# Rework of the first phase of project_inputs: layer-norm split between VectorE and ScalarE per token tile, packed hi/lo router projection, and unrolled interleaving of transposes with the first two weight blocks

A Trainium2 kernel in raw Bass, reviewed for correctness before it was run.

## The reference

~~~python
import numpy as np
import jax
import jax.numpy as jnp
def _softmax(x, axis=-1):
    return jax.nn.softmax(x, axis=axis)
def _gelu(x):
    return jax.nn.gelu(x, approximate=True)
def _silu(x):
    return jax.nn.silu(x)
def _sigmoid(x):
    return jax.nn.sigmoid(x)
def _layernorm(x, axis=-1, eps=1e-05):
    m = jnp.mean(x, axis=axis, keepdims=True)
    v = jnp.var(x, axis=axis, keepdims=True)
    return (x - m) / jnp.sqrt(v + eps)
def _scatter_add(tgt, idx, src, axis=0):
    return tgt.at[idx].add(src)
def _segment_sum(src, seg, n):
    return jax.ops.segment_sum(src, seg, n)
kernel_name = 'mk_prb_d1_jaxref_r4_80b870'
def setup_inputs(seed: int=0):
    np.random.seed(seed)
    _w = jnp.asarray
    def _L0_attn_setup():
        import jax, jax.numpy as jnp
        import numpy as np
        HEADS = 32
        key = jax.random.key(seed)
        ks = jax.random.split(key, 5)
        H = 1024
        B, S = (2, 512)
        w_scale = 1.0 / np.sqrt(H)
        return {'x': jax.random.normal(ks[0], (B, S, H), dtype=jnp.float32), 'attn_qkvw': jax.random.normal(ks[1], (H, 3 * H), dtype=jnp.float32) * w_scale, 'attn_qkvb': jax.random.normal(ks[2], (3 * H,), dtype=jnp.float32) * 0.02, 'attn_ow': jax.random.normal(ks[3], (H, H), dtype=jnp.float32) * w_scale, 'attn_ob': jax.random.normal(ks[4], (H,), dtype=jnp.float32) * 0.02}
    _L0_attn_in = _L0_attn_setup()
    def _L0_ffn_setup():
        import jax, jax.numpy as jnp
        import numpy as np
        IN_F = 1024
        OUT_F = 1024
        RANK = 8
        NUM_EXPERTS = 64
        TOP_K = 16
        ROUTER_DIM = 16
        ALPHA = 32
        SCALING = ALPHA / TOP_K
        BOTTLENECK = NUM_EXPERTS * RANK
        key = jax.random.key(seed)
        ks = jax.random.split(key, 5)
        x = jax.random.normal(ks[0], (4, 1024, IN_F), dtype=jnp.float32)
        bound_a = float(np.sqrt(6.0 / IN_F))
        A_w = jax.random.uniform(ks[1], (BOTTLENECK, IN_F), jnp.float32, -bound_a, bound_a)
        B_w = jax.random.normal(ks[2], (OUT_F, BOTTLENECK), dtype=jnp.float32) * 0.02
        Wq_w = jax.random.normal(ks[3], (ROUTER_DIM, IN_F), dtype=jnp.float32) * 0.02
        keys = jax.random.normal(ks[4], (NUM_EXPERTS, ROUTER_DIM), dtype=jnp.float32) * 0.01
        return {'x': x, 'A_w': A_w, 'B_w': B_w, 'Wq_w': Wq_w, 'keys': keys}
    _L0_ffn_in = _L0_ffn_setup()
    _d = {'L0_attn_x': _L0_attn_in['x'], 'L0_attn_attn_qkvw': _L0_attn_in['attn_qkvw'], 'L0_attn_attn_qkvb': _L0_attn_in['attn_qkvb'], 'L0_attn_attn_ow': _L0_attn_in['attn_ow'], 'L0_attn_attn_ob': _L0_attn_in['attn_ob'], 'L0_ffn_A_w': _L0_ffn_in['A_w'], 'L0_ffn_B_w': _L0_ffn_in['B_w'], 'L0_ffn_Wq_w': _L0_ffn_in['Wq_w'], 'L0_ffn_keys': _L0_ffn_in['keys']}
    _x0 = _d['L0_attn_x']
    _d['L0_attn_x'] = jax.random.normal(jax.random.fold_in(jax.random.key(seed), 1), (1, 2048, 1024), dtype=_x0.dtype)
    del _x0
    return _d
def reference(L0_attn_x, L0_attn_attn_qkvw, L0_attn_attn_qkvb, L0_attn_attn_ow, L0_attn_attn_ob, L0_ffn_A_w, L0_ffn_B_w, L0_ffn_Wq_w, L0_ffn_keys):
    def _L0_attn_ref(x, attn_qkvw, attn_qkvb, attn_ow, attn_ob):
        import jax, jax.numpy as jnp
        import numpy as np
        HEADS = 32
        B, S, H = x.shape
        hd = H // HEADS
        scale = 1.0 / np.sqrt(hd)
        qkv = x @ attn_qkvw + attn_qkvb
        qkv = qkv.reshape(B, S, 3, HEADS, hd)
        q = jnp.transpose(qkv[:, :, 0], (0, 2, 1, 3))
        k = jnp.transpose(qkv[:, :, 1], (0, 2, 1, 3))
        v = jnp.transpose(qkv[:, :, 2], (0, 2, 1, 3))
        scores = jnp.einsum('bhqd,bhkd->bhqk', q, k) * scale
        probs = jax.nn.softmax(scores, axis=-1)
        ctx = jnp.einsum('bhqk,bhkd->bhqd', probs, v)
        ctx = jnp.transpose(ctx, (0, 2, 1, 3)).reshape(B, S, H)
        return ctx @ attn_ow + attn_ob
    def _L0_ffn_ref(x, A_w, B_w, Wq_w, keys):
        import jax, jax.numpy as jnp
        import numpy as np
        IN_F = 1024
        OUT_F = 1024
        RANK = 8
        NUM_EXPERTS = 64
        TOP_K = 16
        ROUTER_DIM = 16
        ALPHA = 32
        SCALING = ALPHA / TOP_K
        BOTTLENECK = NUM_EXPERTS * RANK
        q = jnp.einsum('bsd,rd->bsr', x, Wq_w)
        scores = jnp.einsum('bsr,er->bse', q, keys)
        top_vals, top_idx = jax.lax.top_k(scores, TOP_K)
        top_w = jax.nn.softmax(top_vals, axis=-1)
        gate = jnp.sum(jax.nn.one_hot(top_idx, NUM_EXPERTS, dtype=top_w.dtype) * top_w[..., None], axis=-2)
        z = jnp.einsum('bsd,nd->bsn', x, A_w)
        z = z.reshape(*z.shape[:-1], NUM_EXPERTS, RANK)
        z_gated = (z * gate[..., None]).reshape(*z.shape[:-2], BOTTLENECK)
        out = jnp.einsum('bsn,on->bso', z_gated, B_w) * SCALING
        return out
    x = L0_attn_x
    xn = _layernorm(x, axis=-1)
    x = x + _L0_attn_ref(xn, L0_attn_attn_qkvw, L0_attn_attn_qkvb, L0_attn_attn_ow, L0_attn_attn_ob) + _L0_ffn_ref(xn, L0_ffn_A_w, L0_ffn_B_w, L0_ffn_Wq_w, L0_ffn_keys)
    return x
_drawn_inputs = setup_inputs
def setup_inputs(seed=0):
    import zlib
    import numpy as np
    out = dict(_drawn_inputs(seed))
    spreads = {}
    factors = {'L0_attn_attn_qkvb': 2.833, 'L0_attn_attn_ob': 2.885}
    for name, (base, spread) in spreads.items():
        noise = np.random.default_rng([zlib.crc32(name.encode()), seed]).standard_normal(out[name].shape)
        drawn = base * np.exp(spread * noise) if base else spread * noise
        out[name] = jnp.asarray(drawn.astype(out[name].dtype))
    for name, factor in factors.items():
        out[name] = (out[name] * factor).astype(out[name].dtype)
    return out
~~~

## The kernel before

This version passed the check below.

Parts that the change does not touch are left out, as marked.

~~~python
from contextlib import ExitStack
import concourse.bass as bass
from concourse import mybir
F32 = mybir.dt.float32
F32R = mybir.dt.float32r
ALU = mybir.AluOpType
ACT = mybir.ActivationFunctionType
AX_X = mybir.AxisListType.X
P = 128
T = 2048
D = 1024
HEADS = 32
HD = D // HEADS
SCALE = HD ** -0.5
EPS = 1e-5
KT = D // P
TT = T // P
NQ = 512
QB = T // NQ
CHUNK = NQ // P
EXPERTS = 64
RANK = 8
BOTTLENECK = EXPERTS * RANK
ROUTER = 16
SCALING = 2.0
LOWEST = -3.0e38
ROUTER_BLOCK = 0
QK_BLOCKS = 2 * D // P
Z_BLOCKS = BOTTLENECK // P
Z0 = 1 + QK_BLOCKS
BLOCKS = Z0 + Z_BLOCKS
WROW = KT * P + 1
WSLOT = (KT * P // HD + 1) * HD
V_TILES = 8
V_GROUPS = (D // NQ) * (TT // V_TILES)
V_STEPS = V_GROUPS * KT
V_SLOTS = 4
PACK = 3 * HD
BASE_TILE = 0
CHAIN_TILES = [3, 6, 9, 12, 14]
POOL_TILES = [1, 2, 4, 5, 7, 8, 10, 11, 13, 15]
POOL_ORDER = [2, 3, 4, 5, 6, 7, 8, 9, 10, 11, 12, 13, 15, 14]
LAST_CHAIN_TILES = [3, 6, 9]
LAST_POOL_TILES = [1, 2, 4, 5, 7, 8, 10]
LAST_POOL_ORDER = [2, 3, 4, 5, 6, 7, 8, 9, 10]
LAST_ONES_TILES = [11, 12, 13, 14, 15]
LAST = HEADS - 1
SLOTS = 3
RING = 8
LEAD = 4
TRANSPOSED_AT = TT - LEAD + 1
WIDE_FROM = (HEADS - 2, TT - LEAD)
SUMS_AT, RECIPROCAL_AT = 6, 9
OUT_KT = KT + Z_BLOCKS
READY_KT = OUT_KT - 1
FIRST_KT = 4
EARLY = 6
def wait(eng, sem, value):
    if isinstance(value, int) and value <= 0:
        return
    eng.wait_ge(sem, value)
def project_inputs(nc, x, wcat, wv, vb, keys_t, qk_scr, v_scr, gate_scr, cz_scr, ehi, qk0, part_max0):
    with ExitStack() as ctx:
        def sb(name, shape, dt=F32):
            return ctx.enter_context(nc.sbuf_tensor(name, shape, dt))
        def sem(name):
            return ctx.enter_context(nc.semaphore(name))
        xhi = sb("xhi", [P, KT, T], F32R)
        xlo = sb("xlo", [P, KT, T], F32R)
        wraw = sb("wraw", [P, 2, WSLOT])
        whi = sb("whi", [P, 2, KT * P], F32R)
        wlo = sb("wlo", [P, 2, KT * P], F32R)
        elo = sb("elo", [P, 2, T])
        stage = sb("stage", [P, 2 * T])
        ident = sb("ident", [P, P])
        keys = sb("keys", [ROUTER, EXPERTS])
        vbias = sb("vbias", [P, D])
        stats = sb("stats", [P, CHUNK, 2, 6])
        mv = sb("mv", [P, CHUNK, 2])
        std = sb("std", [P, CHUNK, 2])
        top = sb("top", [P, TT, 16])
        gsum = sb("gsum", [P, TT, 2])
        row_max0 = sb("first_row_max", [P, TT])
        neg_max0 = sb("first_neg_max", [TT, P])
        ps = ctx.enter_context(nc.psum_tensor("ps_a", [P, 8, NQ], F32))
        ps_flat = ps[:, :, :].rearrange("p b n -> p (b n)")
        x_in = stage[:, :].rearrange("p (s d) -> p s d", s=CHUNK)
        xn = ehi[:, :, :].rearrange("p u (v d) -> p (u v) d", v=2)
        qr_t = elo[0:ROUTER, 1, :]
        sc_flat = stage[:, T:T + TT * EXPERTS]
        sc = sc_flat.rearrange("p (t e) -> p t e", e=EXPERTS)
        left_flat = stage[:, T + TT * EXPERTS:T + 2 * TT * EXPERTS]
        left = left_flat.rearrange("p (t e) -> p t e", e=EXPERTS)
        gate_t = stage[0:EXPERTS, 0:T]
        gates = stage[:, :].rearrange("p (u t) -> p u t", u=2)
        x_loaded = [sem(f"x_loaded{i}") for i in range(CHUNK)]
        ident_done = sem("ident_done")
        keys_loaded = sem("keys_loaded")
        stats_done = sem("stats_done")
        stats_seen = sem("stats_seen")
        mean_done = sem("mean_done")
        var_ready = sem("var_ready")
        std_ready = sem("std_ready")
        rstd_done = sem("rstd_done")
        xn_ready = sem("xn_ready")
        xt_ready = sem("xt_ready")
        xhi_done = sem("xhi_done")
        xlo_done = sem("xlo_done")
        w_loaded = [sem("w_loaded0"), sem("w_loaded1")]
        whi_done = sem("whi_done")
        wlo_done = sem("wlo_done")
        mm_ready = sem("mm_ready")
        hi_done = sem("hi_done")
        lo_done = sem("lo_done")
# ... lines 115 to 147 left out
        def v_step(n):
            return (KT - 1 + V_TILES) * (n // KT) + (n % KT + 1 if n % KT < KT - 1 else KT - 1 + V_TILES)
        def v_tile(g, j):
            return (KT - 1 + V_TILES) * g + KT + j
        def v_place(g):
            return divmod(g, TT // V_TILES)
        QK_STORED = 32 * QK_BLOCKS // 2
        V_STORED = 16 * V_GROUPS
        v_out = elo[:, :, :].rearrange("p u (v d) -> p (u v) d", v=CHUNK)
        def transposed(t):
            u = t % 2
            return ps[:, 4 + 2 * u:6 + 2 * u, :].rearrange("p b (k n) -> p (b k) n", n=P)
        def pair(i):
            return [(u, 2 * i + u + 1) for u in range(2)]
        qp0, kp0 = (qk0[:, u, :] for u in range(2))
        def maxima0(q):
            return [divmod(n, QB) for n in range(5 * (q - 2), min(5 * (q - 1), QB * TT))] if q >= 2 else []
        def bank0(t, b):
            return 4 + (QB * t + b) % 4
        block = ctx.enter_context(nc.Block())
        @block.sync
        def _(sp):
            def load_w(blk, slot):
                sp.dma_start(wraw[:, slot, 0:WROW], wcat[bass.ds(blk, 1), :, :].rearrange("a p n -> (a p) n")) \
                    .then_inc(w_loaded[slot], 16)
            def load_gates(b, u):
                for r in range(RANK):
                    sp.dma_start(gates[r::RANK, u, :], gate_scr[16 * b:16 * b + 16, :]) \
                        .then_inc(gates_loaded[u], 16)
            def store_qk(blk, u):
                row = (blk - 1) * P
                for part, ev in ((0, ehi), (1, elo)):
                    sp.dma_start(qk_scr[part, bass.ds(row, P), :], ev[:, u, :]).then_inc(stored[u], 16)
            for t in range(CHUNK):
                sp.dma_start(x_in[:, t, :], x[t * P:(t + 1) * P, :]).then_inc(x_loaded[t], 16)
            load_w(0, 0)
            load_w(1, 1)
            sp.dma_start(keys[:, :], keys_t).then_inc(keys_loaded, 16)
            sp.dma_start(vbias[:, :], vb.partition_broadcast(P)).then_inc(vbias_loaded, 16)
            with sp.Fori(1, QB) as c:
                for t in range(CHUNK):
                    sp.wait_ge(xn_ready, CHUNK * c + t - CHUNK + 1)
                    sp.dma_start(x_in[:, t, :], x[bass.ds((CHUNK * c + t) * P, P), :]).then_inc(x_loaded[t], 16)
            sp.wait_ge(wlo_done, 1)
            load_w(2, 0)
            def after_qk(i):
                for u, blk in pair(i):
                    sp.wait_ge(lo_done, quarter(blk, 3))
                    store_qk(blk, u)
                    load_w(blk + 2, (u + 1) % 2)
# ... lines 198 to 206 left out
            def store_v(q):
                half, g = v_place(q // 2)
                t = V_TILES * g + CHUNK * (q % 2)
                sp.wait_ge(v_taken, CHUNK * (q + 1))
                sp.dma_start(v_scr[t * P:(t + CHUNK) * P, half * NQ:(half + 1) * NQ].rearrange("(j p) c -> p j c", p=P),
                             v_out[:, CHUNK * (q % 2):CHUNK * (q % 2 + 1), :]).then_inc(stored[q % 2], 16)
            for u, blk in pair(QK_BLOCKS // 2 - 1):
                sp.wait_ge(lo_done, quarter(blk, 3))
                store_qk(blk, u)
                for n in range(2 * u, 2 * u + 2):
# ... lines 217 to 239 left out
            for b in range(Z_BLOCKS):
                blk, u = Z0 + b, b % 2
                sp.wait_ge(lo_done, quarter(blk, 3))
                for half in range(2):
                    c = slice(half * T // 2, (half + 1) * T // 2)
                    sp.dma_start(cz_scr[b * P:(b + 1) * P, c], elo[:, u, c]).then_inc(stored[u], 16)
                if blk + 2 < BLOCKS:
                    load_w(blk + 2, (u + 1) % 2)
# ... lines 248 to 254 left out
        def _(pool):
            pool.memset(ident[:, :], 0.0).then_inc(ident_done, 1)
            pool.wait_ge(ident_done, 1)
            pool.affine_select(out=ident[:, :], in_=ident[:, :], compare_op=ALU.not_equal, fill=1.0,
                               base=0, pattern=[[-1, P]], channel_multiplier=1).then_inc(ident_done, 1)
            def split(blk, slot):
                pool.wait_ge(whi_done, blk + 1)
                pool.tensor_tensor(wlo[:, slot, :], wraw[:, slot, 0:KT * P], whi[:, slot, :].bitcast(F32),
                                   ALU.subtract).then_inc(wlo_done, 1)
            split(0, 0)
            with pool.Fori(0, QK_BLOCKS // 2) as i:
                for u, blk in pair(i):
                    split(blk, (u + 1) % 2)
            for n in range(V_STEPS):
                pool.wait_ge(vhi_done, n + 1)
                pool.tensor_tensor(v_slot(wlo, n), v_slot(wraw, n), v_slot(whi, n).bitcast(F32), ALU.subtract) \
                    .then_inc(vlo_done, 1)
            for blk in range(Z0, BLOCKS):
                split(blk, blk % 2)
            pool.wait_ge(wlo_done, BLOCKS)
            pool.wait_ge(stored[1], QK_STORED)
            pool.memset(kp0[PACK:PACK + 1, :].bitcast(F32), 1.0).then_inc(ones0_done, 1)
            pool.wait_ge(ones0_done, 1)
        @block.tensor
        def _(pe):
            pe.wait_ge(ident_done, 2)
            def transpose_x(c, half):
                for t in (2 * half, 2 * half + 1):
                    n = CHUNK * c + t
                    pe.wait_ge(xn_ready, n + 1)
                    wait(pe, xlo_done, n - 1)
                    for k in range(KT):
                        last = pe.transpose(ps[:, 4 + 2 * (t % 2) + k // 4, (k % 4) * P:(k % 4 + 1) * P],
                                            xn[:, t, k * P:(k + 1) * P], ident[:, :])
                    last.then_inc(xt_ready, 1)
            def project(slot, nb):
                n = 0
                tk = bass.ds(nb * NQ, NQ)
                for k in range(KT):
                    wk = slice(k * P, (k + 1) * P)
                    for w, xx in ((whi, xhi), (whi, xlo), (wlo, xhi)):
                        last = pe.matmul(ps_flat[:, tk], w[:, slot, wk], xx[:, k, tk],
                                         start=(n == 0), stop=(n == 3 * KT - 1))
                        n += 1
                last.then_inc(mm_ready, 1)
            def qk_block(u, blk):
                pe.wait_ge(wlo_done, blk + 1)
                for nb in range(QB):
                    wait(pe, lo_done, quarter(blk - 1, nb))
                    project((u + 1) % 2, nb)
            def first_block(blk, c):
                pe.wait_ge(wlo_done, blk + 1)
                if blk == 0:
                    pe.wait_ge(xhi_done, CHUNK * (c + 1))
                    pe.wait_ge(xlo_done, CHUNK * (c + 1))
                else:
                    pe.wait_ge(lo_done, c + 1)
                project(blk, c)
            for half in range(2):
                transpose_x(0, half)
            with pe.Fori(1, QB) as c:
                for blk in range(2):
                    transpose_x(c, blk)
                    first_block(blk, c - 1)
            for blk in range(2):
                first_block(blk, QB - 1)
            pe.wait_ge(lo_done, quarter(0, 3))
            pe.wait_ge(keys_loaded, 16)
            for t in range(TT):
                last = pe.matmul(ps[:, 6 + t // 8, (t % 8) * EXPERTS:(t % 8 + 1) * EXPERTS],
                                 qr_t[:, t * P:(t + 1) * P], keys[:, :], start=True, stop=True)
            last.then_inc(score_ready, 1)
            qk_block(1, 2)
            pe.wait_ge(gate_ready, 1)
            for t in range(TT):
                last = pe.transpose(ps[0:EXPERTS, 4 + t // 4, (t % 4) * P:(t % 4 + 1) * P], sc[:, t, :], ident[:, :])
            last.then_inc(gtr_ready, 1)
            with pe.Fori(1, QK_BLOCKS // 2) as i:
                for u, blk in pair(i):
                    qk_block(u, blk)
            pe.wait_ge(gate_t_ready, 1)
            for n in range(V_STEPS):
                g, k = divmod(n, KT)
                pe.wait_ge(vlo_done, n + 1)
                for j in range(V_TILES):
                    if k == 0 and g >= 1:
                        pe.wait_ge(v_taken, V_TILES * (g - 1) + j + 1)
                    elif k == 0 and j < QB:
                        pe.wait_ge(lo_done, quarter(Z0 - 1, j))
                    t = V_TILES * v_place(g)[1] + j
                    for i, (xx, w) in enumerate(((xhi, whi), (xlo, whi), (xhi, wlo))):
                        last = pe.matmul(ps[:, j, :], xx[:, k, t * P:(t + 1) * P], v_slot(w, n),
                                         start=(k == 0 and i == 0), stop=(k == KT - 1 and i == 2))
                    if k == KT - 1:
                        last.then_inc(v_ready, 1)
                if k < KT - 1:
                    last.then_inc(v_ready, 1)
            def maximum0(t, b):
                n = QB * t + b
                if n == 0:
                    pe.wait_ge(kq0_loaded, 16 * 6)
                    pe.wait_ge(v_taken, V_TILES * V_GROUPS)
                wait(pe, max0_free, n - 3)
                pe.matmul(ps[:, bank0(t, b), :], qp0[0:PACK, t * P:(t + 1) * P], kp0[0:PACK, b * NQ:(b + 1) * NQ],
                          start=True, stop=True).then_inc(max0_ready, 1)
            for z in range(Z_BLOCKS):
                blk = Z0 + z
                pe.wait_ge(wlo_done, blk + 1)
                for nb in range(QB):
                    if z == 0:
                        pe.wait_ge(v_taken, V_TILES * (V_GROUPS - 1) + nb + 1)
                    else:
                        pe.wait_ge(lo_done, quarter(blk - 1, nb))
                    left0 = maxima0(QB * z + nb)
                    n = 0
                    for k in range(KT):
# ... lines 371 to 375 left out
                        if left0 and k in (0, 2, 3, 5, 6):
                            maximum0(*left0.pop(0))
                    last.then_inc(mm_ready, 1)
            pe.wait_ge(rowmax0_ready, 1)
            pe.wait_ge(max0_free, QB * TT)
            pe.transpose(ps[0:TT, 4, 0:P], row_max0[:, :], ident[:, :]).then_inc(flip0_ready, 1)
        @block.scalar
        def _(act):
            def round_w(blk, slot, loads):
                act.wait_ge(w_loaded[slot], 16 * loads)
                wait(act, mm_ready, product(blk - 2, 3) if not isinstance(blk, int) or blk >= 2 else 0)
                act.activation(whi[:, slot, :], wraw[:, slot, 0:KT * P], ACT.Copy).then_inc(whi_done, 1)
            def deviation(c, half):
                for t in (2 * half, 2 * half + 1):
                    act.wait_ge(var_ready, CHUNK * c + t + 1)
                    act.activation(std[:, t, 0:1], mv[:, t, 1:2], ACT.Sqrt).then_inc(std_ready, 1)
            def round_x(c, half):
                for t in (2 * half, 2 * half + 1):
                    act.wait_ge(xt_ready, CHUNK * c + t + 1)
                    act.activation(xhi[:, :, bass.ds((CHUNK * c + t) * P, P)], transposed(t), ACT.Copy) \
                        .then_inc(xhi_done, 1)
            deviation(0, 0)
            deviation(0, 1)
            round_x(0, 0)
            round_w(0, 0, 1)
            round_w(1, 1, 1)
            with act.Fori(1, QB) as c:
                deviation(c, 0)
                round_x(c - 1, 1)
                deviation(c, 1)
                round_x(c, 0)
            round_x(QB - 1, 1)
            def q_part(u, blk, nb):
                c = slice(nb * NQ, (nb + 1) * NQ)
                act.wait_ge(mm_ready, product(blk, nb))
                act.activation(ehi[:, u, c].bitcast(F32R), ps[:, nb, :], ACT.Identity,
                               bias=wraw[:, (u + 1) % 2, KT * P:WROW]).then_inc(hi_done, 1)
            def round_v(n):
                act.wait_ge(vw_loaded[n % V_SLOTS], 16 * (n // V_SLOTS + 1))
                if n < V_SLOTS:
                    act.wait_ge(mm_ready, product(Z0 - 2 + n // 2, 3))
                else:
                    act.wait_ge(v_ready, v_step(n - V_SLOTS))
                act.activation(v_slot(whi, n), v_slot(wraw, n), ACT.Copy).then_inc(vhi_done, 1)
            for u, blk in pair(0):
                for nb in range(QB):
# ... lines 422 to 434 left out
            for u, blk in pair(QK_BLOCKS // 2 - 1):
                act.wait_ge(stored[u], 32 * (QK_BLOCKS // 2 - 1))
                for nb in range(QB):
                    if nb == 1 and u == 0:
# ... lines 439 to 442 left out
                    q_part(u, blk, nb)
            for n in range(2, V_STEPS):
                round_v(n)
            for blk in range(Z0, BLOCKS):
                if blk < Z0 + 2:
                    act.wait_ge(v_ready, v_step(V_STEPS - 3 + 2 * (blk - Z0)))
                round_w(blk, blk % 2, blk // 2 + 1)
        @block.vector
        def _(dve):
            def normalise(c, half):
                for t in (2 * half, 2 * half + 1):
                    n = CHUNK * c + t
                    dve.wait_ge(x_loaded[t], 16 * (c + 1))
                    for part in range(2):
                        dve.bn_stats(stats[:, t, part, :], x_in[:, t, part * 512:(part + 1) * 512]) \
                            .then_inc(stats_done, 1)
                    dve.wait_ge(stats_done, 2 * n + 2)
                    dve.sem_inc(stats_seen, 1)
                    dve.bn_aggr(mv[:, t, :], stats[:, t, :, :]).then_inc(mean_done, 1)
                    dve.wait_ge(mean_done, n + 1)
                    dve.tensor_scalar(mv[:, t, 1:2], mv[:, t, 1:2], EPS, None, ALU.add).then_inc(var_ready, 1)
                for t in (2 * half, 2 * half + 1):
                    n = CHUNK * c + t
                    dve.wait_ge(std_ready, n + 1)
                    dve.reciprocal(std[:, t, 1:2], std[:, t, 0:1]).then_inc(rstd_done, 1)
                    dve.wait_ge(rstd_done, n + 1)
                    wait(dve, xt_ready, n - CHUNK + 1)
                    dve.tensor_scalar(xn[:, t, :], x_in[:, t, :], mv[:, t, 0:1], std[:, t, 1:2],
                                      ALU.subtract, ALU.mult).then_inc(xn_ready, 1)
            def rest_x(c, half):
                for t in (2 * half, 2 * half + 1):
                    n = CHUNK * c + t
                    dve.wait_ge(xhi_done, n + 1)
                    tok = bass.ds(n * P, P)
                    dve.tensor_tensor(xlo[:, :, tok], transposed(t), xhi[:, :, tok].bitcast(F32), ALU.subtract) \
                        .then_inc(xlo_done, 1)
            def router_query(c):
                dve.wait_ge(mm_ready, product(0, c))
                tok = bass.ds(c * NQ, NQ)
                dve.tensor_copy(qr_t[:, tok], ps_flat[0:ROUTER, tok]).then_inc(lo_done, 1)
            normalise(0, 0)
            normalise(0, 1)
            rest_x(0, 0)
            with dve.Fori(1, QB) as c:
                normalise(c, 0)
                rest_x(c - 1, 1)
                normalise(c, 1)
                rest_x(c, 0)
                router_query(c - 1)
            rest_x(QB - 1, 1)
            router_query(QB - 1)
            def rest(u, blk):
                for nb in range(QB):
                    c = slice(nb * NQ, (nb + 1) * NQ)
                    dve.wait_ge(hi_done, hi_count(blk, nb))
                    dve.scalar_tensor_tensor(out=elo[:, u, c].bitcast(F32R), in0=ps[:, nb, :],
                                             scalar=wraw[:, (u + 1) % 2, KT * P:WROW], in1=ehi[:, u, c],
                                             op0=ALU.add, op1=ALU.subtract).then_inc(lo_done, 1)
            rest(0, 1)
            steps = [0]
# ... lines 503 to 538 left out
            dve.wait_ge(gtr_ready, 1)
            dve.tensor_copy(gate_t, ps[0:EXPERTS, 4:8, :].rearrange("p b n -> p (b n)")).then_inc(gate_t_ready, 1)
            with dve.Fori(1, QK_BLOCKS // 2) as i:
                for u, blk in pair(i):
# ... lines 543 to 545 left out
            for n in range(V_GROUPS * V_TILES):
                g, j = divmod(n, V_TILES)
                half = v_place(g)[0]
                dve.wait_ge(v_ready, v_tile(g, j))
                dve.wait_ge(stored[j // CHUNK], QK_STORED + 16 * g)
                dve.tensor_tensor(v_out[:, j, :], ps[:, j, :], vbias[:, half * NQ:(half + 1) * NQ], ALU.add) \
                    .then_inc(v_taken, 1)
            for b in range(Z_BLOCKS):
# ... lines 554 to 556 left out
                for nb in range(QB):
# ... lines 558 to 564 left out
                    c = slice(nb * NQ, (nb + 1) * NQ)
                    dve.wait_ge(mm_ready, quarter(blk, nb))
                    dve.tensor_tensor(elo[:, u, c], ps[:, nb, :], gates[:, u, c], ALU.mult).then_inc(lo_done, 1)
            dve.wait_ge(flip0_ready, 1)
            dve.tensor_scalar(neg_max0[:, :].bitcast(F32R), ps[0:TT, 4, 0:P], -1.0, None, ALU.mult) \
                .then_inc(neg0_ready, 1)
def attend(nc, qk_scr, v_scr, recip_scr, cz_scr, w2, w_early, early_loaded, qk0, part_max0, craw, ready_loaded, tail):
    with ExitStack() as ctx:
        def sb(name, shape, dt=F32):
            return ctx.enter_context(nc.sbuf_tensor(name, shape, dt))
        def sem(name):
            return ctx.enter_context(nc.semaphore(name))
# ... lines 577 to 590 left out
        ps = ctx.enter_context(nc.psum_tensor("ps_b", [P, 8, NQ], F32))
        ST_BANKS, RING_BANKS = 3, 4
        RING_BANK, PV_BANK = 3, 7
# ... lines 594 to 683 left out
        def slot(h, t):
            return ((TT - 1) * h + t - 1) % RING
        def tile(h, t):
            return psum_q[h % 2] if based(h, t) else probs[slot(h, t)]
        previous = {}
# ... lines 689 to 771 left out
        def _(pool):
            pool.memset(ident[:, :], 0.0).then_inc(ident_done, 1)
            pool.wait_ge(ident_done, 1)
            pool.affine_select(out=ident[:, :], in_=ident[:, :], compare_op=ALU.not_equal, fill=1.0,
# ... lines 776 to 780 left out
            pool.wait_ge(ones_done, SLOTS)
            def add(h, t):
                n = pool_tiles(h).index(t)
                acc = psum_p[h % 2]
                if n == 1:
                    wait(pool, sum_ready, h - 1)
                else:
                    pool.wait_ge(pool_done, pool_adds(h) + n - 1)
                pool.wait_ge(exp_done, 64 * h + 4 * t + 4)
                first = acc if n > 1 else tile(h, pool_tiles(h)[0])
                pool.tensor_tensor(acc[:, :], first[:, :], tile(h, t)[:, :], ALU.add).then_inc(pool_done, 1)
            def normalise(h):
                pool.wait_ge(raw_done, h + 1)
                pool.wait_ge(recip_loaded, 16 * QB * (h + 1))
                wait(pool, ctx_stored[h % 2], 16 * QB * (h // 2))
                pool.tensor_tensor(out_ctx[h % 2][:, :], raw_ctx[h % 3][:, :], recip_b[:, :], ALU.mult) \
                    .then_inc(ctx_ready, 1)
# ... lines 798 to 905 left out
        def _(act):
            def take_raw(h):
                act.wait_ge(pv_done, TT * (h + 1))
                wait(act, ctx_ready, h - 2)
                act.activation(raw_ctx[h % 3][:, :], ps[:, PV_BANK, :], ACT.Copy).then_inc(raw_done, 1)
            def take_sums(h):
                act.wait_ge(sum_ready, h + 1)
                wait(act, sums_spread, 16 * QB * h)
                act.activation(sums_b[:, :], ps[:, ring_bank(("sum", h, 0, 0)), :], ACT.Copy).then_inc(sums_taken, 1)
            def wait_tile(h, t):
                if based(h, t):
                    wait(act, sum_ready, h - 1)
                    return
                if previous[h, t] is None:
# ... lines 920 to 941 left out
        def _(dve):
# ... lines 943 to 947 left out
            def take_transposed(h):
# ... lines 949 to 952 left out
                dve.tensor_scalar(neg_max[h % 2][:, :].bitcast(F32R), ps[0:TT, ring_bank(u), 0:P], -1.0, None,
                                  ALU.mult).then_inc(neg_ready, 1)
            def reciprocal(h):
                dve.wait_ge(sums_spread, 16 * QB * (h + 1))
                wait(dve, recip_stored, 16 * h)
                dve.reciprocal(recip_q[:, :], sums_q[:, :]).then_inc(recip_done, 1)
            def row_maxima(h):
                dve.wait_ge(mx_free, 64 * h)
# ... lines 961 to 972 left out
def project_output(nc, x, w2, bias, cz_scr, w_early, early_loaded, ehi, recip_scr, craw, ready_loaded, tail, out):
    with ExitStack() as ctx:
        def sb(name, shape, dt=F32):
            return ctx.enter_context(nc.sbuf_tensor(name, shape, dt))
        def sem(name):
            return ctx.enter_context(nc.semaphore(name))
# ... lines 979 to 986 left out
        ps = ctx.enter_context(nc.psum_tensor("ps_c", [P, 8, NQ], F32))
# ... lines 988 to 1004 left out
        PIECES = {0: [(0, FIRST_KT), (FIRST_KT, READY_KT), (READY_KT, OUT_KT)], 1: [(0, READY_KT), (READY_KT, OUT_KT)]}
        chi_part = sem("chi_part")
        clo_part = sem("clo_part")
        def piece_done(u, piece, part, whole):
            if piece == len(PIECES[u]) - 1:
                return whole, u + 1
# ... lines 1011 to 1015 left out
        def _(sp):
            def load(i, u):
                tok = bass.ds((2 * i + u) * P, P)
                sp.dma_start(craw[:, u, :, :], cz_scr[:, tok].rearrange("(k p) t -> p k t", p=P)) \
                    .then_inc(c_loaded[u], 16)
                sp.dma_start(xt[:, u, :], x[tok, :]).then_inc(x_loaded[u], 16)
            def load_w(k):
                sp.dma_start(w_late[:, k - EARLY, :], w2[k * P:(k + 1) * P, :]).then_inc(w_loaded[k - EARLY], 16)
            for k in range(EARLY, EARLY + 3):
                load_w(k)
# ... lines 1026 to 1039 left out
            for u in range(2):
                sp.dma_start(craw[:, u, READY_KT, :], cz_scr[READY_KT * P:OUT_KT * P, u * P:(u + 1) * P]) \
                    .then_inc(c_loaded[u], 16)
            sp.dma_start(ob[:, :], bias.partition_broadcast(P)).then_inc(ob_loaded, 16)
            for u in range(2):
                sp.dma_start(xt[:, u, :], x[u * P:(u + 1) * P, :]).then_inc(x_loaded[u], 16)
            with sp.Fori(0, TT // 2 - 1) as i:
                for u in range(2):
# ... lines 1048 to 1050 left out
                    load(i + 1, u)
                    sp.dma_start(out[bass.ds((2 * i + u) * P, P), :], res[:, u, :]).then_inc(out_stored[u], 16)
            for u in range(2):
                n = TT - 1 + u
# ... lines 1055 to 1059 left out
        def _(pool):
            pool.wait_ge(last_recip_loaded, 16 * QB)
            pool.tensor_tensor(sums_b[:, :], raw_last[:, :], recip_b[:, :], ALU.mult).then_inc(last_ready, 1)
            pool.wait_ge(last_ready, 1)
            pool.wait_ge(ob_loaded, 16)
            with pool.Fori(0, TT // 2) as i:
                for u in range(2):
                    pool.wait_ge(x_loaded[u], 16 * (i + 1))
                    pool.tensor_tensor(xt[:, u, :], xt[:, u, :], ob[:, :], ALU.add).then_inc(xb_done, 1)
        @block.tensor
        def _(pe):
            def tile(i, u, first=False):
                if not first:
                    pe.wait_ge(chi_done, 2 * i + u + 1)
                    pe.wait_ge(clo_done, 2 * i + u + 1)
                wait(pe, res_ready, 2 * i + u - 1)
                n = 0
                for k in range(OUT_KT):
# ... lines 1078 to 1082 left out
                    if first and u == 0:
                        pe.wait_ge(whi_done, k + 1)
                        pe.wait_ge(wlo_done, k + 1)
                    for c, w in ((chi, whi), (chi, wlo), (clo, whi)):
                        for b in range(2):
                            last = pe.matmul(ps[:, 2 * u + b, :], c[:, u, k, :], w[:, k, b * NQ:(b + 1) * NQ],
                                             start=(n == 0), stop=(n == 3 * OUT_KT - 1))
                        n += 1
                last.then_inc(mm_ready, 1)
            tile(0, 0, True)
            tile(0, 1, True)
# ... lines 1094 to 1097 left out
        def _(act):
            def split(i, u):
                act.wait_ge(c_loaded[u], 16 * (i + 1))
                wait(act, mm_ready, 2 * i + u - 1)
                act.activation(chi[:, u, :, :], craw[:, u, :, :], ACT.Copy).then_inc(chi_done, 1)
            def split_piece(u, piece):
                k0, k1 = PIECES[u][piece]
                act.wait_ge(ready_loaded[u] if k1 <= READY_KT else c_loaded[u], 16)
                act.activation(chi[:, u, k0:k1, :], craw[:, u, k0:k1, :], ACT.Copy) \
                    .then_inc(piece_done(u, piece, chi_part, chi_done)[0], 1)
            def split_w(k):
                act.wait_ge(early_loaded if k < EARLY else w_loaded[k - EARLY], 16)
                act.activation(whi[:, k, :], raw_w(k), ACT.Copy).then_inc(whi_done, 1)
            split_piece(0, 0)
            split_w(0)
# ... lines 1113 to 1123 left out
        def _(dve):
            def split(i, u):
                dve.wait_ge(chi_done, 2 * i + u + 1)
                dve.tensor_tensor(clo[:, u, :, :], craw[:, u, :, :], chi[:, u, :, :].bitcast(F32), ALU.subtract) \
                    .then_inc(clo_done, 1)
            def split_piece(u, piece):
                k0, k1 = PIECES[u][piece]
                dve.wait_ge(*piece_done(u, piece, chi_part, chi_done))
                dve.tensor_tensor(clo[:, u, k0:k1, :], craw[:, u, k0:k1, :], chi[:, u, k0:k1, :].bitcast(F32),
                                  ALU.subtract).then_inc(piece_done(u, piece, clo_part, clo_done)[0], 1)
            def split_w(k):
                dve.wait_ge(whi_done, k + 1)
                dve.tensor_tensor(wlo[:, k, :], raw_w(k), whi[:, k, :].bitcast(F32), ALU.subtract) \
                    .then_inc(wlo_done, 1)
            def finish(i, u):
                dve.wait_ge(mm_ready, 2 * i + u + 1)
                dve.wait_ge(xb_done, 2 * i + u + 1)
                wait(dve, out_stored[u], 16 * i)
                dve.tensor_tensor(res[:, u, :], ps[:, 2 * u:2 * u + 2, :].rearrange("p b n -> p (b n)"),
                                  xt[:, u, :], ALU.add).then_inc(res_ready, 1)
            split_piece(0, 0)
            split_w(0)
            dve.wait_ge(last_spread, 16 * QB)
            dve.reciprocal(recip_q[:, :], sums_q[:, :]).then_inc(last_recip, 1)
            split_w(1)
            split_piece(0, 1)
# ... lines 1150 to 1163 left out
def build(nc, x, wcat, wv, vb, keys_t, w2, bias, out):
    qk_scr = nc.dram_tensor("qk_scr", [2, 2 * D, T], F32, kind="Internal").ap()
    v_scr = nc.dram_tensor("v_scr", [T, D], F32, kind="Internal").ap()
    gate_scr = nc.dram_tensor("gate_scr", [EXPERTS, T], F32, kind="Internal").ap()
    recip_scr = nc.dram_tensor("recip_scr", [T], F32, kind="Internal").ap()
    cz_scr = nc.dram_tensor("cz_scr", [D + BOTTLENECK, T], F32, kind="Internal").ap()
    with ExitStack() as ctx:
        with nc.sbuf_tensor("ehi", [P, 2, T], F32) as ehi:
            pass
        qk0 = ctx.enter_context(nc.sbuf_tensor("qk0", [P, 2, T], F32R))
        part_max0 = ctx.enter_context(nc.sbuf_tensor("part_max0", [P, TT, QB], F32))
        project_inputs(nc, x, wcat, wv, vb, keys_t, qk_scr, v_scr, gate_scr, cz_scr, ehi, qk0, part_max0)
        w_early = ctx.enter_context(nc.sbuf_tensor("w2_early", [P, EARLY, D], F32))
        early_loaded = ctx.enter_context(nc.semaphore("early_loaded"))
        craw = ctx.enter_context(nc.sbuf_tensor("craw", [P, 2, OUT_KT, P], F32))
        ready_loaded = [ctx.enter_context(nc.semaphore(f"ready_loaded{u}")) for u in range(2)]
        tail = [ctx.enter_context(nc.sbuf_tensor(n, [P, w], F32))
                for n, w in (("raw_last", NQ), ("sums_b", NQ), ("recip_b", NQ), ("sums_q", T // P), ("recip_q", T // P))]
        tail.append(ctx.enter_context(nc.semaphore("last_spread")))
        attend(nc, qk_scr, v_scr, recip_scr, cz_scr, w2, w_early, early_loaded, qk0, part_max0, craw, ready_loaded, tail)
        project_output(nc, x, w2, bias, cz_scr, w_early, early_loaded, ehi, recip_scr, craw, ready_loaded, tail, out)
def kernel(**inputs):
# ... lines 1186 to 1193 left out
    cols = np.concatenate([router, qkvw[:, :2 * D], np.asarray(inputs["L0_ffn_A_w"]).T], axis=1)
    wcat = np.zeros((BLOCKS, P, WROW), np.float32)
    wcat[:, :, :KT * P] = cols.reshape(KT, P, BLOCKS, P).transpose(2, 1, 0, 3).reshape(BLOCKS, P, KT * P)
    wcat[1:Z0, :, KT * P] = qkvb[:2 * D].reshape(Z0 - 1, P)
    arrays = {
        "x": x,
        "wcat": wcat,
        "wv": np.ascontiguousarray(qkvw[:, 2 * D:]),
        "vb": np.ascontiguousarray(qkvb[2 * D:]),
        "keys_t": np.ascontiguousarray(np.asarray(inputs["L0_ffn_keys"]).T),
        "w2": np.concatenate([np.asarray(inputs["L0_ffn_B_w"]).T, np.asarray(inputs["L0_attn_attn_ow"])], axis=0),
        "bias": np.ascontiguousarray(inputs["L0_attn_attn_ob"]),
    }
    nc = bacc.Bacc("TRN2", target_bir_lowering=False, num_devices=1)
    aps = [nc.dram_tensor(n, a.shape, F32, kind="ExternalInput").ap() for n, a in arrays.items()]
    out = nc.dram_tensor("out", [T, D], F32, kind="ExternalOutput").ap()
    build(nc, *aps, out)
    r = run_bass_kernel_spmd(nc, [arrays], core_ids=[0])
    return r.results[0]["out"].reshape(1, T, D)
~~~

## The change

The router needs only 16 of the 128 columns in its weight block. Its high and low halves are therefore packed side by side as a 32-column stationary operand, one accumulation per chunk yields both partial queries, and the score matmul adds them through keys stacked twice. The normalising pass moves from VectorE to ScalarE as `scale * x + bias` with bias = -mean * rstd. The opening loops are unrolled so that statistics, normalisation, transposes, rounding and the first q block form a pipeline one tile deep, with TensorE filling the gaps between transposes.

~~~diff
--- before.py
+++ after.py
@@ -72,9 +72,9 @@
         wlo = sb("wlo", [P, 2, KT * P], F32R)
         elo = sb("elo", [P, 2, T])
         stage = sb("stage", [P, 2 * T])
         ident = sb("ident", [P, P])
-        keys = sb("keys", [ROUTER, EXPERTS])
+        keys = sb("keys", [2 * ROUTER, EXPERTS])
         vbias = sb("vbias", [P, D])
         stats = sb("stats", [P, CHUNK, 2, 6])
         mv = sb("mv", [P, CHUNK, 2])
         std = sb("std", [P, CHUNK, 2])
@@ -85,9 +85,9 @@
         ps = ctx.enter_context(nc.psum_tensor("ps_a", [P, 8, NQ], F32))
         ps_flat = ps[:, :, :].rearrange("p b n -> p (b n)")
         x_in = stage[:, :].rearrange("p (s d) -> p s d", s=CHUNK)
         xn = ehi[:, :, :].rearrange("p u (v d) -> p (u v) d", v=2)
-        qr_t = elo[0:ROUTER, 1, :]
+        qr_t = elo[0:2 * ROUTER, 1, :]
         sc_flat = stage[:, T:T + TT * EXPERTS]
         sc = sc_flat.rearrange("p (t e) -> p t e", e=EXPERTS)
         left_flat = stage[:, T + TT * EXPERTS:T + 2 * TT * EXPERTS]
         left = left_flat.rearrange("p (t e) -> p t e", e=EXPERTS)
@@ -101,8 +101,9 @@
         mean_done = sem("mean_done")
         var_ready = sem("var_ready")
         std_ready = sem("std_ready")
         rstd_done = sem("rstd_done")
+        shift_ready = sem("shift_ready")
         xn_ready = sem("xn_ready")
         xt_ready = sem("xt_ready")
         xhi_done = sem("xhi_done")
         xlo_done = sem("xlo_done")
@@ -153,8 +154,12 @@
             return divmod(g, TT // V_TILES)
         QK_STORED = 32 * QK_BLOCKS // 2
         V_STORED = 16 * V_GROUPS
         v_out = elo[:, :, :].rearrange("p u (v d) -> p (u v) d", v=CHUNK)
+        w_router = whi[:, 0, 0:2 * KT * ROUTER].rearrange("p (k m) -> p k m", k=KT)
+        raw_router = wraw[:, 0, 0:KT * P].rearrange("p (k m) -> p k m", m=P)
+        def router_bank(c):
+            return c + 1 if c < QB - 1 else 4
         def transposed(t):
             u = t % 2
             return ps[:, 4 + 2 * u:6 + 2 * u, :].rearrange("p b (k n) -> p (b k) n", n=P)
         def pair(i):
@@ -260,10 +265,14 @@
             def split(blk, slot):
                 pool.wait_ge(whi_done, blk + 1)
                 pool.tensor_tensor(wlo[:, slot, :], wraw[:, slot, 0:KT * P], whi[:, slot, :].bitcast(F32),
                                    ALU.subtract).then_inc(wlo_done, 1)
-            split(0, 0)
-            with pool.Fori(0, QK_BLOCKS // 2) as i:
+            pool.wait_ge(whi_done, 1)
+            pool.tensor_tensor(w_router[:, :, ROUTER:2 * ROUTER], raw_router[:, :, 0:ROUTER],
+                               w_router[:, :, 0:ROUTER].bitcast(F32), ALU.subtract).then_inc(wlo_done, 1)
+            split(1, 1)
+            split(2, 0)
+            with pool.Fori(1, QK_BLOCKS // 2) as i:
                 for u, blk in pair(i):
                     split(blk, (u + 1) % 2)
             for n in range(V_STEPS):
                 pool.wait_ge(vhi_done, n + 1)
@@ -277,17 +286,37 @@
             pool.wait_ge(ones0_done, 1)
         @block.tensor
         def _(pe):
             pe.wait_ge(ident_done, 2)
-            def transpose_x(c, half):
-                for t in (2 * half, 2 * half + 1):
-                    n = CHUNK * c + t
-                    pe.wait_ge(xn_ready, n + 1)
-                    wait(pe, xlo_done, n - 1)
-                    for k in range(KT):
-                        last = pe.transpose(ps[:, 4 + 2 * (t % 2) + k // 4, (k % 4) * P:(k % 4 + 1) * P],
-                                            xn[:, t, k * P:(k + 1) * P], ident[:, :])
-                    last.then_inc(xt_ready, 1)
+            def transpose_x(n):
+                t = n % CHUNK
+                pe.wait_ge(xn_ready, n + 1)
+                wait(pe, xlo_done, n - 1)
+                for k in range(KT):
+                    last = pe.transpose(ps[:, 4 + 2 * (t % 2) + k // 4, (k % 4) * P:(k % 4 + 1) * P],
+                                        xn[:, t, k * P:(k + 1) * P], ident[:, :])
+                last.then_inc(xt_ready, 1)
+            def router(c):
+                pe.wait_ge(wlo_done, 1)
+                pe.wait_ge(xlo_done, CHUNK * (c + 1))
+                tk = slice(c * NQ, (c + 1) * NQ)
+                for k in range(KT):
+                    for xx in (xhi, xlo):
+                        last = pe.matmul(ps[0:2 * ROUTER, router_bank(c), :], w_router[:, k, :], xx[:, k, tk],
+                                         start=(k == 0 and xx is xhi), stop=(k == KT - 1 and xx is xlo))
+                last.then_inc(mm_ready, 1)
+            def first_block(c, ks):
+                if ks[0] == 0:
+                    pe.wait_ge(wlo_done, 2)
+                    wait(pe, lo_done, c)
+                tk = slice(c * NQ, (c + 1) * NQ)
+                for k in ks:
+                    wk = slice(k * P, (k + 1) * P)
+                    for i, (w, xx) in enumerate(((whi, xhi), (whi, xlo), (wlo, xhi))):
+                        last = pe.matmul(ps[:, c, :], w[:, 1, wk], xx[:, k, tk],
+                                         start=(k == 0 and i == 0), stop=(k == KT - 1 and i == 2))
+                if ks[-1] == KT - 1:
+                    last.then_inc(mm_ready, 1)
             def project(slot, nb):
                 n = 0
                 tk = bass.ds(nb * NQ, NQ)
                 for k in range(KT):
@@ -301,24 +330,18 @@
                 pe.wait_ge(wlo_done, blk + 1)
                 for nb in range(QB):
                     wait(pe, lo_done, quarter(blk - 1, nb))
                     project((u + 1) % 2, nb)
-            def first_block(blk, c):
-                pe.wait_ge(wlo_done, blk + 1)
-                if blk == 0:
-                    pe.wait_ge(xhi_done, CHUNK * (c + 1))
-                    pe.wait_ge(xlo_done, CHUNK * (c + 1))
-                else:
-                    pe.wait_ge(lo_done, c + 1)
-                project(blk, c)
-            for half in range(2):
-                transpose_x(0, half)
-            with pe.Fori(1, QB) as c:
-                for blk in range(2):
-                    transpose_x(c, blk)
-                    first_block(blk, c - 1)
-            for blk in range(2):
-                first_block(blk, QB - 1)
+            for n in range(CHUNK):
+                transpose_x(n)
+            for c in range(QB - 1):
+                transpose_x(CHUNK * (c + 1))
+                router(c)
+                for i, ks in enumerate((range(0, 3), range(3, 6), range(6, KT))):
+                    transpose_x(CHUNK * (c + 1) + 1 + i)
+                    first_block(c, ks)
+            router(QB - 1)
+            first_block(QB - 1, range(KT))
             pe.wait_ge(lo_done, quarter(0, 3))
             pe.wait_ge(keys_loaded, 16)
             for t in range(TT):
                 last = pe.matmul(ps[:, 6 + t // 8, (t % 8) * EXPERTS:(t % 8 + 1) * EXPERTS],
@@ -384,28 +407,35 @@
             def round_w(blk, slot, loads):
                 act.wait_ge(w_loaded[slot], 16 * loads)
                 wait(act, mm_ready, product(blk - 2, 3) if not isinstance(blk, int) or blk >= 2 else 0)
                 act.activation(whi[:, slot, :], wraw[:, slot, 0:KT * P], ACT.Copy).then_inc(whi_done, 1)
-            def deviation(c, half):
-                for t in (2 * half, 2 * half + 1):
-                    act.wait_ge(var_ready, CHUNK * c + t + 1)
-                    act.activation(std[:, t, 0:1], mv[:, t, 1:2], ACT.Sqrt).then_inc(std_ready, 1)
-            def round_x(c, half):
-                for t in (2 * half, 2 * half + 1):
-                    act.wait_ge(xt_ready, CHUNK * c + t + 1)
-                    act.activation(xhi[:, :, bass.ds((CHUNK * c + t) * P, P)], transposed(t), ACT.Copy) \
-                        .then_inc(xhi_done, 1)
-            deviation(0, 0)
-            deviation(0, 1)
-            round_x(0, 0)
-            round_w(0, 0, 1)
-            round_w(1, 1, 1)
-            with act.Fori(1, QB) as c:
-                deviation(c, 0)
-                round_x(c - 1, 1)
-                deviation(c, 1)
-                round_x(c, 0)
-            round_x(QB - 1, 1)
+            def deviation(n):
+                t = n % CHUNK
+                act.wait_ge(var_ready, n + 1)
+                act.activation(std[:, t, 0:1], mv[:, t, 1:2], ACT.Sqrt).then_inc(std_ready, 1)
+            def normalise(n):
+                t = n % CHUNK
+                act.wait_ge(shift_ready, n + 1)
+                wait(act, xt_ready, n - CHUNK + 1)
+                act.activation(xn[:, t, :], x_in[:, t, :], ACT.Identity, bias=mv[:, t, 0:1], scale=std[:, t, 1:2])                     .then_inc(xn_ready, 1)
+            def round_x(n):
+                act.wait_ge(xt_ready, n + 1)
+                act.activation(xhi[:, :, n * P:(n + 1) * P], transposed(n % CHUNK), ACT.Copy).then_inc(xhi_done, 1)
+            for n in range(TT):
+                if n >= CHUNK:
+                    round_x(n - 2)
+                if n >= 1:
+                    normalise(n - 1)
+                deviation(n)
+                if 2 <= n < CHUNK:
+                    round_x(n - 2)
+                if n == 3:
+                    act.wait_ge(w_loaded[0], 16)
+                    act.activation(w_router[:, :, 0:ROUTER], raw_router[:, :, 0:ROUTER], ACT.Copy).then_inc(whi_done, 1)
+                    round_w(1, 1, 1)
+            round_x(TT - 2)
+            normalise(TT - 1)
+            round_x(TT - 1)
             def q_part(u, blk, nb):
                 c = slice(nb * NQ, (nb + 1) * NQ)
                 act.wait_ge(mm_ready, product(blk, nb))
                 act.activation(ehi[:, u, c].bitcast(F32R), ps[:, nb, :], ACT.Identity,
@@ -448,49 +478,46 @@
                     act.wait_ge(v_ready, v_step(V_STEPS - 3 + 2 * (blk - Z0)))
                 round_w(blk, blk % 2, blk // 2 + 1)
         @block.vector
         def _(dve):
-            def normalise(c, half):
-                for t in (2 * half, 2 * half + 1):
-                    n = CHUNK * c + t
-                    dve.wait_ge(x_loaded[t], 16 * (c + 1))
-                    for part in range(2):
-                        dve.bn_stats(stats[:, t, part, :], x_in[:, t, part * 512:(part + 1) * 512]) \
-                            .then_inc(stats_done, 1)
-                    dve.wait_ge(stats_done, 2 * n + 2)
-                    dve.sem_inc(stats_seen, 1)
-                    dve.bn_aggr(mv[:, t, :], stats[:, t, :, :]).then_inc(mean_done, 1)
-                    dve.wait_ge(mean_done, n + 1)
-                    dve.tensor_scalar(mv[:, t, 1:2], mv[:, t, 1:2], EPS, None, ALU.add).then_inc(var_ready, 1)
-                for t in (2 * half, 2 * half + 1):
-                    n = CHUNK * c + t
-                    dve.wait_ge(std_ready, n + 1)
-                    dve.reciprocal(std[:, t, 1:2], std[:, t, 0:1]).then_inc(rstd_done, 1)
-                    dve.wait_ge(rstd_done, n + 1)
-                    wait(dve, xt_ready, n - CHUNK + 1)
-                    dve.tensor_scalar(xn[:, t, :], x_in[:, t, :], mv[:, t, 0:1], std[:, t, 1:2],
-                                      ALU.subtract, ALU.mult).then_inc(xn_ready, 1)
-            def rest_x(c, half):
-                for t in (2 * half, 2 * half + 1):
-                    n = CHUNK * c + t
-                    dve.wait_ge(xhi_done, n + 1)
-                    tok = bass.ds(n * P, P)
-                    dve.tensor_tensor(xlo[:, :, tok], transposed(t), xhi[:, :, tok].bitcast(F32), ALU.subtract) \
-                        .then_inc(xlo_done, 1)
+            def statistics(n):
+                t = n % CHUNK
+                dve.wait_ge(x_loaded[t], 16 * (n // CHUNK + 1))
+                for part in range(2):
+                    dve.bn_stats(stats[:, t, part, :], x_in[:, t, part * 512:(part + 1) * 512])                         .then_inc(stats_done, 1)
+            def variance(n):
+                t = n % CHUNK
+                dve.wait_ge(stats_done, 2 * n + 2)
+                dve.sem_inc(stats_seen, 1)
+                wait(dve, xn_ready, n - CHUNK + 1)
+                dve.bn_aggr(mv[:, t, :], stats[:, t, :, :]).then_inc(mean_done, 1)
+                dve.wait_ge(mean_done, n + 1)
+                dve.tensor_scalar(mv[:, t, 1:2], mv[:, t, 1:2], EPS, None, ALU.add).then_inc(var_ready, 1)
+            def shift(n):
+                t = n % CHUNK
+                dve.wait_ge(std_ready, n + 1)
+                dve.reciprocal(std[:, t, 1:2], std[:, t, 0:1]).then_inc(rstd_done, 1)
+                dve.wait_ge(rstd_done, n + 1)
+                dve.tensor_scalar(mv[:, t, 0:1], mv[:, t, 0:1], std[:, t, 1:2], -1.0, ALU.mult, ALU.mult)                     .then_inc(shift_ready, 1)
+            def rest_x(n):
+                dve.wait_ge(xhi_done, n + 1)
+                tok = slice(n * P, (n + 1) * P)
+                dve.tensor_tensor(xlo[:, :, tok], transposed(n % CHUNK), xhi[:, :, tok].bitcast(F32), ALU.subtract)                     .then_inc(xlo_done, 1)
             def router_query(c):
                 dve.wait_ge(mm_ready, product(0, c))
-                tok = bass.ds(c * NQ, NQ)
-                dve.tensor_copy(qr_t[:, tok], ps_flat[0:ROUTER, tok]).then_inc(lo_done, 1)
-            normalise(0, 0)
-            normalise(0, 1)
-            rest_x(0, 0)
-            with dve.Fori(1, QB) as c:
-                normalise(c, 0)
-                rest_x(c - 1, 1)
-                normalise(c, 1)
-                rest_x(c, 0)
-                router_query(c - 1)
-            rest_x(QB - 1, 1)
+                dve.tensor_copy(qr_t[:, c * NQ:(c + 1) * NQ], ps[0:2 * ROUTER, router_bank(c), :]).then_inc(lo_done, 1)
+            for n in range(TT):
+                statistics(n)
+                if n >= 1:
+                    shift(n - 1)
+                if n >= 3:
+                    rest_x(n - 3)
+                variance(n)
+                if n >= CHUNK and n % CHUNK == CHUNK - 1:
+                    router_query(n // CHUNK - 1)
+            shift(TT - 1)
+            for n in range(TT - 3, TT):
+                rest_x(n)
             router_query(QB - 1)
             def rest(u, blk):
                 for nb in range(QB):
                     c = slice(nb * NQ, (nb + 1) * NQ)
@@ -1199,9 +1226,9 @@
         "x": x,
         "wcat": wcat,
         "wv": np.ascontiguousarray(qkvw[:, 2 * D:]),
         "vb": np.ascontiguousarray(qkvb[2 * D:]),
-        "keys_t": np.ascontiguousarray(np.asarray(inputs["L0_ffn_keys"]).T),
+        "keys_t": np.tile(np.asarray(inputs["L0_ffn_keys"]).T, (2, 1)),
         "w2": np.concatenate([np.asarray(inputs["L0_ffn_B_w"]).T, np.asarray(inputs["L0_attn_attn_ow"])], axis=0),
         "bias": np.ascontiguousarray(inputs["L0_attn_attn_ob"]),
     }
     nc = bacc.Bacc("TRN2", target_bir_lowering=False, num_devices=1)
~~~

## The check

The check is the build for the chip, then a run in the instruction-level simulator with its race detector on. The run must end, and the outputs must be finite and agree with the reference within bounds. The ways it can end:

A. it passes
B. a data race: two accesses to the same memory (SBUF, PSUM or DRAM) that nothing orders, a PSUM bank conflict among them
C. a semaphore race: a wait that different increments can meet, or an increment or clear that is not ordered with a wait and can change what the wait sees
D. deadlock or hang: instructions wait on each other for ever, whether the build finds the cycle, the simulator stops, or the run times out
E. NaN or inf turns up in an output or on the way
F. wrong values: finite, but they differ from the reference by more than the check allows
G. a read of memory that was never written or still holds another tile's data, or an access out of bounds
H. the build refuses the kernel: no space, an operand or instruction that the hardware rules do not allow, or a check of the builder such as low-precision accumulation
I. the chip stops the program with an error

## The review, before the run

**Counts.**
- `mm_ready` still rises as router(0), block(0), router(1), and so on. `first_block` increments only when `ks[-1] == KT - 1`. Router c therefore gives 2c+1 and block 1 gives 2c+2, the old emission order, so the untouched `product` still fits.
- `wlo_done` gets 1 (router), 2 (split 1), 3 (split 2), then 14 from `pool.Fori(1, QK_BLOCKS // 2)`. That is 17 = Z0, as before.
- `lo_done` gets four router copies at n = 7, 11, 15 and the end, as before.

**PSUM banks.**
- Router c writes bank c+1 for c < 3, else bank 4. `first_block(c)` writes bank c, last used by router c-1. `wait(pe, lo_done, c)` means `router_query(c-1)` has read it; bank 0 has no earlier user.
- Router 3 in bank 4 follows `xlo_done >= 16`, so transposes 14 and 15 have been consumed. Scores go to banks 6 and 7 after `lo_done` 4.
- Transpose n reuses the banks of n-2 after `xlo_done >= n-1`. That covers the ScalarE read too, because `rest_x` waits on `xhi_done`.
- The block-1 group is split at k = 0–2, 3–5, 6–7 and has one `start` and one `stop`. The transposes between the pieces touch only banks 4–7, so its written bits survive.

**Small statistics tiles.**
- `shift` overwrites the mean in `mv[:, t, 0:1]`, which ScalarE reads as bias. `bn_aggr` for n+4 waits on `xn_ready >= n+1`, so `normalise(n)` has finished with both `mv` and `std[:, t, 1:2]`.
- `std[:, t, 0:1]` is rewritten only after `var_ready` n+5, which follows the `rstd_done` wait.
- `stats` slots are reused after the `mean_done` wait.

**x_in and xn.**
- ScalarE now reads `x_in`. The reload on SP waits on `xn_ready`, which ScalarE increments, and the `bn_stats` reads precede it through `var_ready` and `shift_ready`.
- `xn` slot t is rewritten after `xt_ready >= n-3`.
- Later `stage` writes (scores, gates) follow router query 3, hence all transposes, hence every `normalise`.

**Deadlock, traced in order.**
- At DVE n = 5, `rest_x(2)` needs `round_x(2)`. That needs transpose 2, which needs `normalise(2)` and `rest_x(0)`; both are earlier.
- At DVE n = 7, `router_query(0)` needs router 0. That needs transpose 4 and `rest_x(3)`, done at n = 6.
- At n = 15, `router_query(2)` needs `rest_x(11)`, done at n = 14, and transpose 12, which needs `normalise(12)` at ScalarE n = 13 and `rest_x(10)` at n = 13.
- Tail: `dev(15)`, `shift(15)`, `normalise(15)`, transpose 15 (needs `rest_x(13)`), `round_x(15)`, `rest_x(15)`, router 3. No cycle appears.

**Weights.**
- `w_router` covers whi slot 0 columns 0:256. ScalarE writes 16 of each 32 columns and GpSimd the other 16, so all are written before PE's `wlo_done >= 1`.
- The slot is rounded again for block 2 only after `product(0, 3)` = 7, which is router 3.
- `load_w(2, 0)` waits on `wlo_done` 1, after both reads of `wraw` slot 0.

**Shapes and dtypes.**
- Stationary is [128, 32] F32R, output is `ps[0:32, bank, :]`, and one bank holds 512 fp32.
- `np.tile(..., (2, 1))` gives [32, 64], matching `keys`. Bytes per partition do not change.
- Both halves of `w_router` are written as F32R.
- The Trainium skill's ScalarE page allows per-partition pointers for both scale and bias. `tensor_scalar` with one pointer and one immediate is ordinary.

**Numerics.**
- Output rows 0–15 hold hi·(xhi+xlo) and rows 16–31 hold lo·(xhi+xlo). The stacked keys sum them, one product term more than before.
- x·rstd − mean·rstd differs from the old form by fp32 rounding, since the mean is small. Top-16 near-ties carry about the same risk as before.

**Least trust:** the in-place mean in `mv` shared between two engines, and the moved router banks. Both are closed by the waits above. The remaining doubt is an operand rule on the 32-column F32R matmul, or a top-k flip.

Chances: A 88%, B 3%, C 1%, D 2%, E 0.5%, F 2.5%, G 0.5%, H 2%, I 0.5%.

Forecast: A.

## The result

The version passed the check. It also gave the right result on a Trainium2 chip.

## Which parts matter

Each of these was run through the same check:

- the change without its part at lines 452 to 1203 (from `def normalise(c, half):`) of the kernel before: was refused by the build ("AssertionError: in_.size() = 1024, out.size() = 2048 in_.shape = (16, 64), out.shape = (32, 64) /   line 1240, in kernel: build(nc, *aps, out) /   line 1205, in build: project_inputs(nc, x, wcat, wv, vb, keys_t, qk_scr, v_scr, gate_scr, cz_scr, ehi, qk0, part_max0)")

## Why

The version passed the build, the simulator with its race detector, and a run on the chip. What follows explains from the code why that is consistent. None of the small slips named below was run.

**PSUM banks.** The router used to accumulate in the bank that block 1 then took over for the same chunk. Now `return c + 1 if c < QB - 1 else 4` puts router c one bank ahead.
- Block 1's chunk c writes bank c, last used by router c-1. `wait(pe, lo_done, c)` holds it until `router_query(c - 1)` has copied that bank out.
- With the router still in bank c, the same wait would be one short: the block could overwrite bank c while VectorE still had to read it.
- Router 3 uses bank 4, which transpose 14 filled. `pe.wait_ge(xlo_done, CHUNK * (c + 1))` is 16 there, so both readers of that tile have finished.

**Split accumulation group.** For chunks 0 to 2, block 1 runs in pieces k = 0–2, 3–5 and 6–7 with transposes between; chunk 3 runs whole. Each chunk has one start, at k = 0, and one stop, at k = 7. The transposes write only banks 4–7. The Trainium skill's PSUM page limits the clearing of written bits to the bank and quadrants of the output, so banks 0–3 keep their partial sums.

**The mean overwritten in place.** `shift` turns `mv[:, t, 0:1]` into -mean·rstd, which ScalarE reads as bias. Tile n+4 uses the same slot. `wait(dve, xn_ready, n - CHUNK + 1)` in `variance` makes VectorE wait until tile n is normalised. It also protects `std[:, t, 1:2]`, because `shift` of a tile follows its `variance` in VectorE's order. The same order also follows without that wait: SP reloads `x_in` slot t for tile n+4 after `xn_ready` n+1, and `statistics` waits for that load ahead of `bn_aggr`, so the explicit wait repeats an order that is already there.

**Progress.** `router_query(0)` comes at VectorE trip n = 7. Router 0 needs `xlo_done` 4, reached by `rest_x(3)` at trip 6, earlier in VectorE's own order. At trips 11 and 15 the needed calls are `rest_x(7)` at trip 10 and `rest_x(11)` at trip 14. Placed at trip 5, `router_query(0)` would come ahead of `rest_x(3)` on the same engine, and router 0 could never start.

**Weights and counts.** ScalarE writes columns 0–15 of each 32-column group of `w_router`, and GpSimd writes 16–31 after `whi_done` 1. PE waits for `wlo_done` 1, so every column is written. `wlo_done` adds 1 + 2 + 14 = 17, as before, and `mm_ready` keeps its alternating order of router and block. `product` itself is not printed.

**Shared memory under other names.** `xn` lies in `ehi`. ScalarE's first `q_part` follows `round_x(TT - 1)`, which waits for `xt_ready` 16, so all transposes have read `xn`. `qr_t` now covers 32 rows of `elo` half 1. The score matmuls read it before PE begins block 2, whose residual goes to that half (u = 1).

**Numbers.** Rows 0–15 carry hi·(xhi + xlo) and rows 16–31 carry lo·(xhi + xlo). The keys stacked twice add them in the score matmul.

**What the run with a part left out decides.** It put back both VectorE's old code and the old `keys_t`. The build stopped at a size mismatch of 1024 against 2048 elements, shapes (16, 64) and (32, 64). It shows that the stacked host array and the wider `keys` tile must go together. It says nothing about the waits or VectorE's new order, since the build ended first. How much margin top-16 selection has on near-ties is not shown either.

## On a chip

A simulator pass alone leaves open rounding on the real engines and hazards that depend on timing; the Trainium skill's VectorE page, for example, reports stale reads of a [P, 1] scalar between consecutive VectorE instructions with no semaphore, and here `dve.wait_ge(rstd_done, n + 1)` stands between the reciprocal and its use. The chip run gave the right result, which settles the point for that run; how near the router's top-16 choice comes to ties on other inputs rests on nothing shown.

## The review in hindsight

The forecast of A was right. The deciding steps were the bank count, with router c in bank c+1 matched to `wait(pe, lo_done, c)`, and the VectorE trip count that puts each needed `rest_x` ahead of its `router_query`. The review also closed the in-place mean with the `xn_ready` wait, which it had named among the places of least trust.

Two small gaps are real. The review did not follow `xn` into `ehi`, although it is a view of that buffer and ScalarE's `q_part` writes there soon afterwards; `round_x(TT - 1)` closes it. It also did not check the widened `qr_t` against block 2's residual in the same half of `elo`; PE's order of the score matmuls before `qk_block(1, 2)` closes that.

The remark that near-ties in the top-16 "carry about the same risk as before" was an estimate. The passing runs are consistent with it but do not measure it.

## What to carry to other kernels

When an accumulator moves to another PSUM bank, redo the semaphore arithmetic for the bank's next writer: a wait that is one lower can be right precisely because the bank shifted by one. When a pass moves to another engine, list every small tile that engine now reads and find the wait that holds back the next write into each slot. When the size of a tile that one DMA fills whole from a host array changes on the chip, as `keys` does here, change the host array with it; the run with a part left out shows the build refusing a mismatch. A run that the build stops for a shape mismatch says nothing about ordering.
